# A change to a kernel

A Trainium2 kernel in Tile for eight cores. Each change is traced through the code before it is run; then its result is given, and at the end why.

## The reference

~~~python
import numpy as np
import jax
import jax.numpy as jnp
def _softmax(x, axis=-1):
    return jax.nn.softmax(x, axis=axis)
def _gelu(x):
    return jax.nn.gelu(x, approximate=True)
def _silu(x):
    return jax.nn.silu(x)
def _sigmoid(x):
    return jax.nn.sigmoid(x)
def _layernorm(x, axis=-1, eps=1e-05):
    m = jnp.mean(x, axis=axis, keepdims=True)
    v = jnp.var(x, axis=axis, keepdims=True)
    return (x - m) / jnp.sqrt(v + eps)
def _scatter_add(tgt, idx, src, axis=0):
    return tgt.at[idx].add(src)
def _segment_sum(src, seg, n):
    return jax.ops.segment_sum(src, seg, n)
kernel_name = 'mk_seq_postln_d1_jaxref_r8_70a1f8'
def setup_float32(seed: int=0):
    np.random.seed(seed)
    _w = jnp.asarray
    def _L0_attn_setup():
        import jax, jax.numpy as jnp
        import numpy as np
        LN_EPS = 1e-05
        key = jax.random.key(0)
        ks = jax.random.split(key, 5)
        B, S, E, H = (4, 128, 128, 16)
        sd = E ** (-0.5)
        return {'x': jax.random.normal(ks[0], (B, S, E), jnp.float32), 'Wq': jax.random.normal(ks[1], (E, E), jnp.float32) * sd, 'Wk': jax.random.normal(ks[2], (E, E), jnp.float32) * sd, 'Wv': jax.random.normal(ks[3], (E, E), jnp.float32) * sd, 'bias_table': jax.random.normal(ks[4], (2 * S - 1, H), jnp.float32) * 0.02, 'ln_gamma': jnp.ones((E,), jnp.float32), 'ln_beta': jnp.zeros((E,), jnp.float32)}
    _L0_attn_in = _L0_attn_setup()
    def _L0_ffn_setup():
        import jax, jax.numpy as jnp
        import numpy as np
        B, T, D, FF, E, TOP_K = (8, 256, 128, 512, 8, 2)
        key = jax.random.key(0)
        kx, kr, k1, k2 = jax.random.split(key, 4)
        x = jax.random.normal(kx, (B, T, D), dtype=jnp.float32)
        Wr = jax.random.normal(kr, (E, D), dtype=jnp.float32) * 0.02
        W1 = jax.random.normal(k1, (E, D, FF), dtype=jnp.float32) * 0.02
        W2 = jax.random.normal(k2, (E, FF, D), dtype=jnp.float32) * 0.02
        return {'x': x, 'Wr': Wr, 'W1': W1, 'W2': W2}
    _L0_ffn_in = _L0_ffn_setup()
    _d = {'L0_attn_x': _L0_attn_in['x'], 'L0_attn_Wq': _L0_attn_in['Wq'], 'L0_attn_Wk': _L0_attn_in['Wk'], 'L0_attn_Wv': _L0_attn_in['Wv'], 'L0_attn_bias_table': _L0_attn_in['bias_table'], 'L0_attn_ln_gamma': _L0_attn_in['ln_gamma'], 'L0_attn_ln_beta': _L0_attn_in['ln_beta'], 'L0_ffn_Wr': _L0_ffn_in['Wr'], 'L0_ffn_W1': _L0_ffn_in['W1'], 'L0_ffn_W2': _L0_ffn_in['W2']}
    _x0 = _d['L0_attn_x']
    _d['L0_attn_x'] = jax.random.normal(jax.random.fold_in(jax.random.key(0), 1), (2, 1024, 128), dtype=_x0.dtype)
    del _x0
    return _d
def reference_float32(L0_attn_x, L0_attn_Wq, L0_attn_Wk, L0_attn_Wv, L0_attn_bias_table, L0_attn_ln_gamma, L0_attn_ln_beta, L0_ffn_Wr, L0_ffn_W1, L0_ffn_W2):
    def _L0_attn_ref(x, Wq, Wk, Wv, bias_table, ln_gamma, ln_beta):
        import jax, jax.numpy as jnp
        import numpy as np
        LN_EPS = 1e-05
        B, S, E = x.shape
        H = bias_table.shape[1]
        d = E // H
        scale = E ** (-0.5)
        q = (x @ Wq.T).reshape(B, S, H, d).transpose(0, 2, 1, 3)
        k = (x @ Wk.T).reshape(B, S, H, d).transpose(0, 2, 1, 3)
        v = (x @ Wv.T).reshape(B, S, H, d).transpose(0, 2, 1, 3)
        attn = jax.nn.softmax(jnp.einsum('bhsd,bhtd->bhst', q, k) * scale, axis=-1)
        rel_idx = jnp.arange(S)[:, None] - jnp.arange(S)[None, :] + (S - 1)
        rel_bias = bias_table[rel_idx].transpose(2, 0, 1)
        attn = attn + rel_bias[None]
        out = jnp.einsum('bhst,bhtd->bhsd', attn, v)
        out = out.transpose(0, 2, 1, 3).reshape(B, S, E)
        mu = out.mean(-1, keepdims=True)
        var = out.var(-1, keepdims=True)
        out = (out - mu) * jax.lax.rsqrt(var + LN_EPS) * ln_gamma + ln_beta
        return out
    def _L0_ffn_ref(x, Wr, W1, W2):
        import jax, jax.numpy as jnp
        import numpy as np
        B, T, D, FF, E, TOP_K = (8, 256, 128, 512, 8, 2)
        Bs, Ts, Ds = x.shape
        Ne = Wr.shape[0]
        xf = x.reshape(-1, Ds)
        N = xf.shape[0]
        logits = xf @ Wr.T
        topk_vals, topk_idx = jax.lax.top_k(logits, TOP_K)
        w = jax.nn.softmax(topk_vals.astype(jnp.float32), axis=-1).astype(x.dtype)
        idx_flat = topk_idx.reshape(-1)
        w_flat = w.reshape(-1)
        sort_idx = jnp.argsort(idx_flat)
        rev = sort_idx // TOP_K
        sw = w_flat[sort_idx]
        perm = xf[rev]
        S = perm.shape[0]
        chunks = perm.reshape(Ne, S // Ne, Ds)
        h = jax.nn.gelu(jnp.einsum('ecd,edf->ecf', chunks, W1), approximate=False)
        eo = jnp.einsum('ecf,efd->ecd', h, W2).reshape(S, Ds)
        out = jnp.zeros((N, Ds), dtype=x.dtype).at[rev].add(eo * sw[:, None])
        return out.reshape(Bs, Ts, Ds)
    x = L0_attn_x
    x = _layernorm(x + _L0_attn_ref(x, L0_attn_Wq, L0_attn_Wk, L0_attn_Wv, L0_attn_bias_table, L0_attn_ln_gamma, L0_attn_ln_beta), axis=-1)
    x = _layernorm(x + _L0_ffn_ref(x, L0_ffn_Wr, L0_ffn_W1, L0_ffn_W2), axis=-1)
    return x
_drawn_inputs = setup_float32
def setup_float32(seed=0):
    import zlib
    import numpy as np
    out = dict(_drawn_inputs(seed))
    spreads = {'L0_attn_ln_gamma': (1.0, 0.2), 'L0_attn_ln_beta': (0.0, 0.1)}
    factors = {}
    for name, (base, spread) in spreads.items():
        noise = np.random.default_rng([zlib.crc32(name.encode()), seed]).standard_normal(out[name].shape)
        drawn = base * np.exp(spread * noise) if base else spread * noise
        out[name] = jnp.asarray(drawn.astype(out[name].dtype))
    for name, factor in factors.items():
        out[name] = (out[name] * factor).astype(out[name].dtype)
    return out
def setup_inputs():
    return {k: jnp.asarray(v).astype(jnp.bfloat16) for k, v in setup_float32(0).items()}
def reference(**inputs):
    out = reference_float32(**{k: v.astype(jnp.float32) for k, v in inputs.items()})
    return jax.tree.map(lambda v: v.astype(jnp.bfloat16), out)
~~~

## The kernel

This version passes the check below. Lines that stand in the diff are not repeated here, as marked.

~~~python
import numpy as np
import ml_dtypes
import concourse.bass as bass
import concourse.tile as tile
from concourse import mybir
BF = mybir.dt.bfloat16
F32 = mybir.dt.float32
U32 = mybir.dt.uint32
ALU = mybir.AluOpType
ACTF = mybir.ActivationFunctionType
AX = mybir.AxisListType
S, E, H, DH = 1024, 128, 16, 8
NE, FF = 8, 512
KT = 8
SCALE = float(E) ** -0.5
EPS = 1e-5
def input_shard_spec():
    return {
# ... lines 19 to 33 stand in the diff
    a[:, 4:76] = np.repeat(512.0 * np.arange(9), 8)[None]
# ... lines 35 to 40 stand in the diff
    for me in range(8):
        a[me, :, 0] = float(me % 4 == 0)
        a[me, :, 1] = float(me % 4 != 0)
        for r in range(8):
            for ep in range(8):
                for e in range(8):
                    a[me, 8 * r + ep, 2 + e] = float(ep < e) + float(r < me and ep == e)
    return a
def kernel(tc, ins, outs):
    nc = tc.nc
    x = ins["L0_attn_x"]
# ... lines 52 to 98 stand in the diff
        wrT = pp.tile([128, NE], BF, name="wrT")
# ... lines 100 to 230 stand in the diff
                nc.vector.max_index(i8[:], m8[:], lgs[:])
                if8 = wk.tile([128, 2], F32, name="if8")
                nc.vector.tensor_copy(if8[:], i8[:, 0:2])
                M1 = wk.tile([128, NE], F32, name="M1")
                M2 = wk.tile([128, NE], F32, name="M2")
# ... lines 236 to 305 stand in the diff
~~~

## The check

Each version is built for the chip and then run in the instruction-level simulator with its race detector on. The run must end, and the outputs must be finite and agree with the reference within bounds. A version can fail by a data race, a semaphore race, a deadlock, NaN or inf, wrong values, a read of memory that it has not written, or a refusal by the build. The simulator fills memory that was never written with NaN and refuses most reads of bytes that still belong to an earlier tile. Tile gives a tile its slot at its first write; tiles of one tag take their slots in the order in which the code first writes them, while other ready work may be reordered; a deadlock over slots is found when the kernel is built.

## Change 1, to the kernel above

~~~diff
--- before.py
+++ after.py
@@ -19,15 +19,14 @@
         "L0_attn_x": ("core_a", None, None),
     }
 def _const_bf():
-    a = np.zeros((128, 4, 128), np.float32)
-    a[:, 0] = np.eye(128)
-    a[:, 3] = np.eye(128)[::-1]
+    a = np.zeros((128, 3, 128), np.float32)
     k = np.arange(128)
-    a[:, 1] = (k[:, None] < k[None, :]).astype(np.float32)
-    a[:, 2] = 1.0
-    return a.reshape(128, 512).astype(ml_dtypes.bfloat16)
+    a[:, 0] = (k[:, None] < k[None, :]).astype(np.float32)
+    a[:, 1] = 1.0
+    a[:, 2] = np.eye(128)[::-1]
+    return a.reshape(128, 384).astype(ml_dtypes.bfloat16)
 def _const_f32():
-    a = np.zeros((128, 4 + 72 + 8 + 2), np.float32)
+    a = np.zeros((128, 102), np.float32)
     e = np.arange(128)
     for m in range(4):
         a[:, m] = ((e // 8) % 4 == m)
@@ -35,6 +34,8 @@
     a[:, 76:84] = np.arange(8)[None]
     a[:, 84] = -0.5
     a[:, 85] = np.e
+    for h in range(16):
+        a[:, 86 + h] = (e // 8 == h)
     return a
 def _const_core():
     a = np.zeros((8, 128, 10), np.float32)
@@ -52,47 +53,34 @@
     bt = ins["L0_attn_bias_table"]
     out = outs[0]
     GROUPS = [list(range(8))]
+    PE, ACT, DVE, POOL = (mybir.EngineType.PE, mybir.EngineType.Activation, mybir.EngineType.DVE,
+                          mybir.EngineType.Pool)
     cbf_d = nc.inline_tensor(_const_bf(), name="cbf")
     cf_d = nc.inline_tensor(_const_f32(), name="cf32")
     cc_d = nc.inline_tensor(_const_core(), name="ccore")
-    pid = nc.sync.partition_id()
-    qoff = nc.sync.snap((pid % 4) * 256, min_val=0, max_val=768)
     with tc.sbuf_pool(name="persist", bufs=1) as pp, \
          tc.sbuf_pool(name="ptp", bufs=3) as ptp, \
-         tc.sbuf_pool(name="work", bufs=2) as wk:
+         tc.sbuf_pool(name="work", bufs=2) as wk, \
+         tc.psum_pool(name="ps", bufs=1) as ps:
+        S = ps.tile([128, 6, 512], F32, name="S")
+        A = ps.tile([128, 512], F32, name="A")
+        M = ps.tile([128, 512], F32, name="M")
         xb = pp.tile([128, KT, E], BF, name="xb")
         xq = pp.tile([128, 2, E], BF, name="xq")
         wqkv = pp.tile([128, 3, E], BF, name="wqkv")
-        cbf = pp.tile([128, 4, 128], BF, name="cbf_s")
-        cf = pp.tile([128, 86], F32, name="cf_s")
+        cbf = pp.tile([128, 3, 128], BF, name="cbf_s")
+        idt = pp.tile([128, 128], BF, name="idt")
+        cf = pp.tile([128, 102], F32, name="cf_s")
         ccore = pp.tile([128, 10], F32, name="cc_s")
-        U = pp.tile([128, 256, H], BF, name="U")
+        U = pp.tile([128, 257, H], BF, name="U")
+        Ut = pp.tile([128, H, 2, 129], BF, name="Ut")
         cb = pp.tile([128, H], BF, name="cb")
-        ext = nc.dram_tensor("bias_ext", [383, H], BF)
+        ext = nc.dram_tensor("bias_ext", [511, H], BF)
         wr = pp.tile([NE, E], BF, name="wr")
         w1 = pp.tile([128, NE, FF], BF, name="w1")
         w2 = pp.tile([128, NE, 4, E], BF, name="w2")
         gam = pp.tile([128, E], BF, name="gam")
         bet = pp.tile([128, E], BF, name="bet")
-        nc.sync.dma_start(out=cbf[:], in_=cbf_d[:, :].rearrange("p (a b) -> p a b", a=4))
-        nc.sync.dma_start(out=xb[:], in_=x[0].rearrange("(j p) e -> p j e", p=128))
-        for i, n in enumerate(["L0_attn_Wq", "L0_attn_Wk", "L0_attn_Wv"]):
-            nc.gpsimd.dma_start(out=wqkv[:, i], in_=ins[n][:, :])
-        nc.sync.dma_start(out=xq[:], in_=x[0, bass.ds(qoff, 256)].rearrange("(t p) e -> p t e", p=128))
-        nc.gpsimd.dma_start(out=cf[:], in_=cf_d[:, :])
-        nc.sync.dma_start(out=ccore[:], in_=cc_d[bass.ds(pid, 1)].rearrange("o p f -> (o p) f"))
-        nc.sync.dma_start(out=ext[0:255], in_=bt[:, :])
-        nc.sync.dma_start(out=ext[255:383], in_=bass.AP(bt, 254 * H, [[0, 128], [1, H]]))
-        nc.sync.dma_start(out=U[:].rearrange("p m h -> p (m h)"), in_=bass.AP(ext, 0, [[H, 128], [1, 256 * H]]))
-        nc.gpsimd.dma_start(out=cb[:], in_=bass.AP(bt, 254 * H, [[0, 128], [1, H]]))
-        nc.gpsimd.dma_start(out=wr[:], in_=ins["L0_ffn_Wr"][:, :])
-        nc.gpsimd.dma_start(out=gam[:], in_=ins["L0_attn_ln_gamma"][:].partition_broadcast(128))
-        nc.gpsimd.dma_start(out=bet[:], in_=ins["L0_attn_ln_beta"][:].partition_broadcast(128))
-        nc.sync.dma_start(out=w1[:], in_=ins["L0_ffn_W1"][:].rearrange("e d f -> d e f"))
-        nc.sync.dma_start(out=w2[:], in_=ins["L0_ffn_W2"][:].rearrange("e (j p) d -> p e j d", p=128))
-        ident = cbf[:, 0]
-        tri = cbf[:, 1]
-        ones = cbf[:, 2]
         xT = pp.tile([128, KT, 128], BF, name="xT")
         xqT = pp.tile([128, 2, 128], BF, name="xqT")
         wT = pp.tile([128, 3, 128], BF, name="wT")
@@ -100,131 +88,184 @@
         kT = pp.tile([128, KT, 128], BF, name="kT")
         qm = pp.tile([128, 2, 4, 128], BF, name="qm")
         vaug = pp.tile([128, KT, H, 9], BF, name="vaug")
-        nc.gpsimd.memset(vaug[:, :, :, 8:9], 1.0)
-        with tc.psum_pool(name="ps0", bufs=1) as ps0:
-            tw = ps0.tile([128, 4, 128], BF, name="tw")
-            for i in range(3):
-                nc.tensor.transpose(tw[:, i], wqkv[:, i], ident)
-            nc.tensor.transpose(tw[:, 3, 0:NE], wr[:], ident[0:NE, 0:NE])
-            nc.vector.tensor_copy(wT[:], tw[:, 0:3])
-            nc.vector.tensor_copy(wrT[:], tw[:, 3, 0:NE])
-            tx = ps0.tile([128, KT, 128], BF, name="tx")
-            for j in range(KT):
-                nc.tensor.transpose(tx[:, j], xb[:, j], ident)
-            nc.vector.tensor_copy(xT[:, 0:4], tx[:, 0:4])
-            nc.scalar.copy(xT[:, 4:8], tx[:, 4:8])
-            txq = ps0.tile([128, 2, 128], BF, name="txq")
-            for t in range(2):
-                nc.tensor.transpose(txq[:, t], xq[:, t], ident)
-            nc.vector.tensor_copy(xqT[:], txq[:])
-            kp = ps0.tile([128, KT, 128], F32, name="kp")
-            for hh in range(2):
-                nc.tensor.matmul(kp[:, 4 * hh:4 * hh + 4], wT[:, 1], xT[:, 4 * hh:4 * hh + 4], start=True, stop=True)
-            nc.vector.tensor_copy(kT[:, 0:4], kp[:, 0:4])
-            nc.scalar.copy(kT[:, 4:8], kp[:, 4:8])
-            qp = ps0.tile([128, 2, 128], F32, name="qp")
-            nc.tensor.matmul(qp[:], wT[:, 0], xqT[:], start=True, stop=True)
-            for m in range(4):
-                nc.vector.tensor_scalar(qm[:, :, m], qp[:], cf[:, m:m + 1], None, op0=ALU.mult)
-            vp = ps0.tile([128, KT, 128], F32, name="vp")
-            for j in range(KT):
-                nc.tensor.matmul(vp[:, j], xT[:, j], wT[:, 2], start=True, stop=True)
-            for hh in range(2):
-                nc.vector.tensor_copy(vaug[:, 4 * hh:4 * hh + 4, :, 0:8],
-                                      vp[:, 4 * hh:4 * hh + 4].rearrange("p j (h d) -> p j h d", d=8))
         vgr = pp.tile([128, 2, H, 8], BF, name="vgr")
-        vng = pp.tile([128, 2, H, 8], BF, name="vng")
+        vcb = pp.tile([128, KT, H, 8], BF, name="vcb")
         bias = pp.tile([128, 2, H, 8], F32, name="bias")
-        nc.vector.tensor_scalar(vng[:], vaug[:, 6:8, :, 0:8], ccore[:, 1:2], None, op0=ALU.mult)
-        with tc.psum_pool(name="ps1", bufs=1) as ps1:
-            vr = ps1.tile([128, 2, H, 8], F32, name="vr")
-            for j in range(2):
-                nc.tensor.matmul(vr[:, j], cbf[:, 3], vaug[:, 6 + j, :, 0:8], start=True, stop=True)
-            nc.vector.tensor_scalar(vgr[:], vr[:], ccore[:, 0:1], None, op0=ALU.mult)
-            bc = ps1.tile([128, 2, H, 8], F32, name="bc")
-            bo = ps1.tile([128, 2, H, 8], F32, name="bo")
-            for t in range(2):
-                srcs = [vaug[:, j, :, 0:8] for j in range(6)]
-                srcs += [vng[:, 0], vng[:, 1]] if t == 0 else [vaug[:, 6, :, 0:8], vng[:, 1]]
-                for j in range(8):
-                    nc.tensor.matmul(bc[:, t], ones, srcs[j], start=(j == 0), stop=(j == 7))
-            first = True
-            for h in range(H):
-                nc.tensor.matmul(bo[:, 0, h], U[:, 128:256, h], vgr[:, 0, h], start=first, stop=True, skip_group_check=True)
-                first = False
-                nc.tensor.matmul(bo[:, 0, h], U[:, 0:128, h], vgr[:, 1, h], start=False, stop=True, skip_group_check=True)
-                nc.tensor.matmul(bo[:, 1, h], U[:, 128:256, h], vgr[:, 1, h], start=False, stop=True, skip_group_check=True)
-            for t in range(2):
-                nc.vector.tensor_tensor(bias[:, t], bc[:, t], cb[:].unsqueeze(2).to_broadcast([128, H, 8]), op=ALU.mult)
-            nc.vector.tensor_tensor(bias[:], bias[:], bo[:], op=ALU.add)
         xbeta = pp.tile([128, 2, E], F32, name="xbeta")
-        for t in range(2):
-            nc.gpsimd.tensor_tensor(xbeta[:, t], xq[:, t], bet[:], op=ALU.add)
-        attn_ps = []
         x1 = pp.tile([128, 2, E], F32, name="x1")
         x1b = pp.tile([128, 2, E], BF, name="x1b")
         x1T = pp.tile([128, 2, 128], BF, name="x1T")
         Msel = pp.tile([128, 2, NE], BF, name="Msel")
         wsel = pp.tile([128, 2, NE], F32, name="wsel")
-        def ln_stats(src, tag):
-            st = wk.tile([128, 6], F32, name="st_" + tag)
-            mv = wk.tile([128, 2], F32, name="mv_" + tag)
-            rs = wk.tile([128, 1], F32, name="rs_" + tag)
-            nc.vector.bn_stats(st[:], src)
-            nc.vector.bn_aggr(mv[:], st[:])
-            ve = wk.tile([128, 1], F32, name="ve_" + tag)
-            nc.vector.tensor_scalar(ve[:], mv[:, 1:2], EPS, None, op0=ALU.add)
-            nc.gpsimd.tensor_tensor(rs[:], ve[:], cf[:, 84:85], op=ALU.pow)
-            return mv, rs
-        with tc.psum_pool(name="psS", bufs=2) as psS, tc.psum_pool(name="psA", bufs=1) as psA, \
-             tc.psum_pool(name="psT", bufs=1) as psT:
-            for qt in range(2):
-                acc = psA.tile([128, H, 9], F32, name=f"acc{qt}")
-                units = [(kt, jp) for kt in range(KT) for jp in range(2)]
-                pts = {}
-                def scores(u):
-                    kt, jp = units[u]
-                    sc = psS.tile([128, 2, 512], F32, name="sc")
-                    for jj in range(2):
-                        j = 2 * jp + jj
-                        nc.tensor.matmul(sc[:, jj], kT[32 * j:32 * j + 32, kt],
-                                         qm[32 * j:32 * j + 32, qt], start=True, stop=True)
-                    pt = ptp.tile([128, 8, 128], BF, name="pt")
-                    nc.scalar.activation(pt[:], sc[:].rearrange("p a (m q) -> p (a m) q", m=4), ACTF.Exp, scale=SCALE)
-                    pts[u] = pt
-                def av(u):
-                    kt, jp = units[u]
-                    pt = pts.pop(u)
-                    for hh in range(8):
-                        h = 8 * jp + hh
-                        nc.tensor.matmul(acc[:, h], pt[:, hh], vaug[:, kt, h],
-                                         start=(u == 0 and hh == 0), stop=True, skip_group_check=True)
-                scores(0)
-                for u in range(1, len(units)):
-                    scores(u)
-                    av(u - 1)
-                av(len(units) - 1)
+        osend = pp.tile([128, 2, E], BF, name="osend")
+        orecv = pp.tile([128, 8, 2, E], BF, name="orecv")
+        cnt_s = pp.tile([8, 1], F32, name="cnt_s")
+        cnt_r = pp.tile([64, 1], F32, name="cnt_r")
+        wch = pp.tile([128, 2, 8], F32, name="wch")
+        zero_b = pp.tile([128, 128], BF, name="zero_b")
+        with tc.manual_schedule(engines={mybir.EngineType.SP, ACT, POOL}):
+            xv = x[0].rearrange("(a p i) e -> p a i e", a=4, i=2)
+            xbv = xb[:].rearrange("p (a i) e -> p a i e", i=2)
+            nc.sync.dma_start(out=wqkv[:, 1], in_=ins["L0_attn_Wk"][:, :])
+            nc.scalar.dma_start(out=xbv[:, 0:2], in_=xv[:, 0:2])
+            pid = nc.sync.partition_id()
+            qoff = nc.sync.snap((pid % 4) * 256, min_val=0, max_val=768)
+            nc.sync.dma_start(out=xq[:], in_=x[0, bass.ds(qoff, 256)].rearrange("(p t) e -> p t e", t=2))
+            nc.scalar.dma_start(out=xbv[:, 2:4], in_=xv[:, 2:4])
+            nc.scalar.dma_start(out=wqkv[:, 0], in_=ins["L0_attn_Wq"][:, :])
+            nc.scalar.dma_start(out=wqkv[:, 2], in_=ins["L0_attn_Wv"][:, :])
+            nc.scalar.dma_start(out=cf[:], in_=cf_d[:, :])
+            nc.gpsimd.memset(zero_b[:], 0.0)
+            nc.gpsimd.affine_select(out=idt[:], in_=zero_b[:], pattern=[[-1, 128]], compare_op=ALU.not_equal,
+                                    fill=1.0, base=0, channel_multiplier=1)
+            nc.gpsimd.memset(vaug[:, :, :, 8:9], 1.0)
+            nc.gpsimd.dma_start(out=ext[0:255], in_=bt[:, :])
+            nc.gpsimd.dma_start(out=ext[255:511], in_=bass.AP(bt, 254 * H, [[0, 256], [1, H]]))
+            nc.gpsimd.dma_start(out=cb[:], in_=bass.AP(bt, 254 * H, [[0, 128], [1, H]]))
+            nc.gpsimd.dma_start(out=wr[:], in_=ins["L0_ffn_Wr"][:, :])
+            nc.gpsimd.dma_start(out=gam[:], in_=ins["L0_attn_ln_gamma"][:].partition_broadcast(128))
+            nc.gpsimd.dma_start(out=bet[:], in_=ins["L0_attn_ln_beta"][:].partition_broadcast(128))
+            nc.sync.dma_start(out=ccore[:], in_=cc_d[bass.ds(pid, 1)].rearrange("o p f -> (o p) f"))
+            nc.sync.dma_start(out=cbf[:], in_=cbf_d[:, :].rearrange("p (a b) -> p a b", a=3))
+            nc.sync.dma_start(out=U[:].rearrange("p m h -> p (m h)"), in_=bass.AP(ext, 0, [[2 * H, 128], [1, 257 * H]]))
+            nc.sync.dma_start(out=w1[:], in_=ins["L0_ffn_W1"][:].rearrange("e d f -> d e f"))
+            nc.sync.dma_start(out=w2[:], in_=ins["L0_ffn_W2"][:].rearrange("e (j p) d -> p e j d", p=128))
+        ident = idt[:]
+        tri = cbf[:, 0]
+        ones = cbf[:, 1]
+        flip = cbf[:, 2]
+        Mb = M[:].bitcast(BF)
+        bps = M[:, 0:256].rearrange("p (t h d) -> p t h d", t=2, d=8)
+        vr = M[:, 256:512].rearrange("p (i c) -> p i c", i=2)
+        tp = Mb[:, 512:640]
+        wrp = Mb[:, 720:728]
+        cntp = M[0:8, 340:341]
+        pos = M[:, 344:360].rearrange("p (t e) -> p t e", t=2)
+        zps = M[:, 0:256].rearrange("p (t c) -> p t c", t=2)
+        def lgp(qt):
+            return M[:, 320 + 8 * qt:328 + 8 * qt]
+        with tc.manual_schedule(engines={PE, ACT, DVE, POOL}):
+            Ab = A[:].bitcast(BF)
+            tw = Ab[:, 0:384].rearrange("p (i c) -> p i c", i=3)
+            tx = S[:, 0].bitcast(BF).rearrange("p (k c) -> p k c", k=KT)
+            txq = Mb[:, 0:256].rearrange("p (t c) -> p t c", t=2)
+            kp = S[:, 1:3].rearrange("p b (k c) -> p (b k) c", c=128)
+            qp = S[:, 3, 0:256].rearrange("p (t c) -> p t c", t=2)
+            vp = S[:, 4:6].rearrange("p b (k c) -> p (b k) c", c=128)
+            nc.tensor.transpose(tw[:, 1], wqkv[:, 1], ident)
+            nc.vector.tensor_copy(wT[:, 1], tw[:, 1])
+            for j in range(4):
+                nc.tensor.transpose(tx[:, j], xb[:, j], ident)
+            nc.vector.tensor_copy(xT[:, 0:4], tx[:, 0:4])
+            for j in range(4, 8):
+                nc.tensor.transpose(tx[:, j], xb[:, j], ident)
+            nc.scalar.copy(xT[:, 4:8], tx[:, 4:8])
+            nc.tensor.matmul(kp[:, 0:4], wT[:, 1], xT[:, 0:4], start=True, stop=True)
+            nc.tensor.transpose(tw[:, 0], wqkv[:, 0], ident)
+            nc.vector.tensor_copy(wT[:, 0], tw[:, 0])
+            for t in range(2):
+                nc.tensor.transpose(txq[:, t], xq[:, t], ident)
+            nc.vector.tensor_copy(xqT[:], txq[:])
+            nc.scalar.copy(kT[:, 0:4], kp[:, 0:4])
+            nc.tensor.matmul(qp, wT[:, 0], xqT[:], start=True, stop=True)
+            nc.tensor.transpose(tw[:, 2], wqkv[:, 2], ident)
+            nc.tensor.matmul(kp[:, 4:8], wT[:, 1], xT[:, 4:8], start=True, stop=True)
+            def mask_q(qt):
+                nc.vector.tensor_tensor(qm[:, qt], qp[:, qt].unsqueeze(1).to_broadcast([128, 4, 128]),
+                                        cf[:, 0:4].unsqueeze(2).to_broadcast([128, 4, 128]), op=ALU.mult)
+            mask_q(0)
+            nc.vector.tensor_copy(wT[:, 2], tw[:, 2])
+            for j in range(KT):
+                nc.tensor.matmul(vp[:, j], xT[:, j], wT[:, 2], start=True, stop=True)
+            steps = [(qt, kt, j) for qt in range(2) for kt in range(KT) for j in range(4)]
+            sizes = [2] + [3] * 20 + [2]
+            groups, o = [], 0
+            for n in sizes:
+                groups.append(steps[o:o + n])
+                o += n
+            NG = len(groups)
+            pts = {}
+            acc = A[:, 0:288].rearrange("p (t h c) -> p t h c", t=2, c=9)
+            def scores(g):
+                b0 = 3 * (g % 2)
+                n = len(groups[g])
+                for i, (qt, kt, j) in enumerate(groups[g]):
+                    nc.tensor.matmul(S[:, b0 + i], kT[32 * j:32 * j + 32, kt], qm[32 * j:32 * j + 32, qt],
+                                     start=True, stop=True)
+                pt = ptp.tile([128, 12, 128], BF, name="pt")
+                nc.scalar.activation(pt[:, 0:4 * n], S[:, b0:b0 + n].rearrange("p b (m q) -> p (b m) q", m=4),
+                                     ACTF.Exp, scale=SCALE)
+                pts[g] = pt
+            def av(g):
+                pt = pts.pop(g)
+                for i, (qt, kt, j) in enumerate(groups[g]):
+                    for m in range(4):
+                        h = 4 * j + m
+                        nc.tensor.matmul(acc[:, qt, h], pt[:, 4 * i + m], vaug[:, kt, h],
+                                         start=(g == 0 and i == 0 and m == 0), stop=True, skip_group_check=True)
+            def vevac(hh):
+                nc.vector.tensor_copy(vaug[:, 4 * hh:4 * hh + 4, :, 0:8],
+                                      vp[:, 4 * hh:4 * hh + 4].rearrange("p j (h d) -> p j h d", d=8))
+            def wr_prep():
+                nc.tensor.transpose(wrp, wr[:], ident[0:NE, 0:NE])
+                nc.vector.tensor_copy(wrT[:], wrp)
+            def vr_prep():
+                for i in range(2):
+                    nc.tensor.matmul(vr[:, i], flip, vaug[:, 6 + i, :, 0:8], start=True, stop=True)
+                nc.vector.tensor_scalar(vgr[:].rearrange("p i h d -> p i (h d)"), vr, ccore[:, 0:1], None, op0=ALU.mult)
+            def vcb_prep():
+                nc.vector.tensor_tensor(vcb[:], vaug[:, :, :, 0:8],
+                                        cb[:].unsqueeze(1).unsqueeze(3).to_broadcast([128, KT, H, 8]), op=ALU.mult)
+                nc.vector.tensor_scalar(vcb[:, 6:8], vcb[:, 6:8], ccore[:, 1:2], None, op0=ALU.mult)
+            def ut_prep(h0, n, eng):
+                eng.tensor_copy(Ut[:, h0:h0 + n, 0], U[:, 0:257:2, h0:h0 + n].rearrange("p m h -> p h m"))
+                eng.tensor_copy(Ut[:, h0:h0 + n, 1, 0:128], U[:, 1:257:2, h0:h0 + n].rearrange("p m h -> p h m"))
+            def bias_const():
+                for t in range(2):
+                    for j in range(KT):
+                        nc.tensor.matmul(bps[:, t], ones, vcb[:, j], start=(t == 0 and j == 0), stop=True,
+                                         skip_group_check=True)
+            def bias_heads(hs):
+                for h in hs:
+                    for t in range(2):
+                        for i in range(2):
+                            o = t + 1 - i
+                            nc.tensor.matmul(bps[:, t, h], Ut[:, h, o % 2, o // 2:o // 2 + 128], vgr[:, i, h],
+                                             start=False, stop=True, skip_group_check=True)
+            def bias_out():
+                nc.vector.tensor_copy(bias[:], bps)
+            def ln_stats(src, tag):
+                st = wk.tile([128, 6], F32, name="st_" + tag)
+                mv = wk.tile([128, 2], F32, name="mv_" + tag)
+                rs = wk.tile([128, 1], F32, name="rs_" + tag)
+                nc.vector.bn_stats(st[:], src)
+                nc.vector.bn_aggr(mv[:], st[:])
+                ve = wk.tile([128, 1], F32, name="ve_" + tag)
+                nc.vector.tensor_scalar(ve[:], mv[:, 1:2], EPS, None, op0=ALU.add)
+                nc.gpsimd.tensor_tensor(rs[:], ve[:], cf[:, 84:85], op=ALU.pow)
+                return mv, rs
+            def epi_attn(qt):
                 rden = wk.tile([128, H], F32, name="rden")
-                nc.vector.reciprocal(rden[:], acc[:, :, 8])
+                nc.vector.reciprocal(rden[:], acc[:, qt, :, 8])
                 at = wk.tile([128, H, 8], F32, name="at")
-                nc.vector.tensor_tensor(at[:], acc[:, :, 0:8], rden[:].unsqueeze(2).to_broadcast([128, H, 8]), op=ALU.mult)
+                nc.vector.tensor_tensor(at[:], acc[:, qt, :, 0:8], rden[:].unsqueeze(2).to_broadcast([128, H, 8]), op=ALU.mult)
                 nc.vector.tensor_tensor(at[:], at[:], bias[:, qt], op=ALU.add)
                 atf = at[:].rearrange("p h d -> p (h d)")
                 mv, rs = ln_stats(atf, "a")
                 y = wk.tile([128, E], F32, name="y")
-                nc.vector.tensor_scalar(y[:], atf, mv[:, 0:1], rs[:], op0=ALU.subtract, op1=ALU.mult)
-                nc.vector.tensor_tensor(y[:], y[:], gam[:], op=ALU.mult)
-                nc.vector.tensor_tensor(y[:], y[:], xbeta[:, qt], op=ALU.add)
+                nc.vector.scalar_tensor_tensor(y[:], atf, mv[:, 0:1], gam[:], op0=ALU.subtract, op1=ALU.mult)
+                nc.vector.scalar_tensor_tensor(y[:], y[:], rs[:], xbeta[:, qt], op0=ALU.mult, op1=ALU.add)
                 mv, rs = ln_stats(y[:], "b")
                 nc.vector.tensor_scalar(x1b[:, qt], y[:], mv[:, 0:1], rs[:], op0=ALU.subtract, op1=ALU.mult)
-                nc.vector.tensor_scalar(x1[:, qt], y[:], mv[:, 0:1], rs[:], op0=ALU.subtract, op1=ALU.mult)
-                tp = psT.tile([128, 128], BF, name="tp")
-                nc.tensor.transpose(tp[:], x1b[:, qt], ident)
-                nc.vector.tensor_copy(x1T[:, qt], tp[:])
-                lg = psT.tile([128, NE], F32, name="lg")
-                nc.tensor.matmul(lg[:], x1T[:, qt], wrT[:], start=True, stop=True)
+                return y, mv, rs
+            def epi_tp(qt):
+                nc.tensor.transpose(tp, x1b[:, qt], ident)
+                nc.vector.tensor_copy(x1T[:, qt], tp)
+            def epi_lg(qt):
+                nc.tensor.matmul(lgp(qt), x1T[:, qt], wrT[:], start=True, stop=True)
+            def epi_sel(qt):
                 lgs = wk.tile([128, NE], F32, name="lgs")
-                nc.vector.tensor_copy(lgs[:], lg[:])
+                nc.vector.tensor_copy(lgs[:], lgp(qt))
                 m8 = wk.tile([128, 8], F32, name="m8")
                 i8 = wk.tile([128, 8], U32, name="i8")
                 nc.vector.max(m8[:], lgs[:])
@@ -236,70 +277,145 @@
                 nc.vector.tensor_scalar(M1[:], cf[:, 76:84], if8[:, 0:1], None, op0=ALU.is_equal)
                 nc.vector.tensor_scalar(M2[:], cf[:, 76:84], if8[:, 1:2], None, op0=ALU.is_equal)
                 nc.vector.tensor_tensor(Msel[:, qt], M1[:], M2[:], op=ALU.add)
+                return m8, M1, M2
+            def epi_w(qt, y, mv, rs, m8, M1, M2):
                 dd = wk.tile([128, 1], F32, name="dd")
                 nc.vector.tensor_tensor(dd[:], m8[:, 1:2], m8[:, 0:1], op=ALU.subtract)
                 ed = wk.tile([128, 1], F32, name="ed")
                 nc.gpsimd.tensor_tensor(ed[:], cf[:, 85:86], dd[:], op=ALU.pow)
+                nc.vector.tensor_scalar(x1[:, qt], y[:], mv[:, 0:1], rs[:], op0=ALU.subtract, op1=ALU.mult)
                 w01 = wk.tile([128, 2], F32, name="w01")
                 nc.vector.tensor_scalar(w01[:, 0:1], ed[:], 1.0, None, op0=ALU.add)
                 nc.vector.reciprocal(w01[:, 0:1], w01[:, 0:1])
                 nc.vector.tensor_tensor(w01[:, 1:2], w01[:, 0:1], ed[:], op=ALU.mult)
                 nc.vector.tensor_scalar(wsel[:, qt], M1[:], w01[:, 0:1], None, op0=ALU.mult)
                 nc.vector.scalar_tensor_tensor(wsel[:, qt], M2[:], w01[:, 1:2], wsel[:, qt], op0=ALU.mult, op1=ALU.add)
-        osend = pp.tile([128, 2, E], BF, name="osend")
-        orecv = pp.tile([128, 8, 2, E], BF, name="orecv")
-        cnt_s = pp.tile([8, 1], F32, name="cnt_s")
-        cnt_r = pp.tile([64, 1], F32, name="cnt_r")
-        wch = pp.tile([128, 2, 8], F32, name="wch")
-        with tc.psum_pool(name="psC", bufs=1) as psC, tc.psum_pool(name="psH", bufs=2) as psH, \
-             tc.psum_pool(name="psY", bufs=2) as psY:
-            cntp = psC.tile([8, 1], F32, name="cntp")
+            st = {}
+            def run(g):
+                if g == 0:
+                    vevac(1)
+                    mask_q(1)
+                elif g == 1:
+                    wr_prep()
+                elif g == 2:
+                    vr_prep()
+                elif g == 3:
+                    vcb_prep()
+                    for t in range(2):
+                        nc.gpsimd.tensor_tensor(xbeta[:, t], xq[:, t], bet[:], op=ALU.add)
+                elif g == 4:
+                    bias_const()
+                    for h in range(0, 10, 2):
+                        ut_prep(h, 2, nc.vector)
+                    for h in range(10, 16, 2):
+                        ut_prep(h, 2, nc.gpsimd)
+                elif g in (7, 8, 9, 10):
+                    bias_heads(range(4 * (g - 7), 4 * (g - 7) + 4))
+                    if g == 10:
+                        bias_out()
+                        st[0] = epi_attn(0)
+                elif g == 15:
+                    epi_tp(0)
+                elif g == 16:
+                    epi_lg(0)
+                    r = epi_sel(0)
+                    epi_w(0, *st[0], *r)
+            scores(0)
+            nc.scalar.copy(kT[:, 4:8], kp[:, 4:8])
+            vevac(0)
+            scores(1)
+            for g in range(NG):
+                if g + 2 < NG:
+                    if g == 0:
+                        run(0)
+                    scores(g + 2)
+                av(g)
+                if g:
+                    run(g)
+            hss = {}
+            Y = [S[:, 4], S[:, 5], A[:], S[:, 4]]
+            def ffn1(t, ep):
+                b0 = 2 * (ep % 2)
+                hp = S[:, b0:b0 + 2].rearrange("p b (f q) -> p b f q", f=4)
+                for ee in range(2):
+                    for f in range(4):
+                        nc.tensor.matmul(hp[:, ee, f], w1[:, 2 * ep + ee, 128 * f:128 * f + 128], x1T[:, t],
+                                         start=True, stop=True)
+                hs = pp.tile([128, 2, 4, 128], BF, name=f"hs{t}{ep}")
+                nc.scalar.activation(hs[:], hp, ACTF.Gelu)
+                hss[t, ep] = hs
+            def ffn2(t, ep):
+                yb = Y[2 * t + ep // 2].rearrange("p (e c) -> p e c", e=4)
+                hs = hss[t, ep]
+                for ee in range(2):
+                    for f in range(4):
+                        nc.tensor.matmul(yb[:, 2 * (ep % 2) + ee], hs[:, ee, f], w2[:, 2 * ep + ee, f],
+                                         start=(ep % 2 == 0 and ee == 0 and f == 0), stop=True, skip_group_check=True)
+            prods = {}
+            def comb(t, half):
+                yb = Y[2 * t + half].rearrange("p (e c) -> p e c", e=4)
+                pr = pp.tile([128, 4, 128], BF, name=f"pr{t}{half}")
+                nc.vector.tensor_tensor(pr[:], yb, wch[:, t, 4 * half:4 * half + 4].unsqueeze(2).to_broadcast([128, 4, 128]),
+                                        op=ALU.mult)
+                for e in range(4):
+                    nc.tensor.matmul(zps[:, t], ident, pr[:, e], start=(t == 0 and half == 0 and e == 0), stop=True,
+                                     skip_group_check=True)
+            def final(t):
+                z = pp.tile([128, E], F32, name=f"z{t}")
+                nc.vector.tensor_tensor(z[:], zps[:, t], x1[:, t], op=ALU.add)
+                mv, rs = ln_stats(z[:], "c")
+                nc.vector.tensor_scalar(osend[:, t], z[:], mv[:, 0:1], rs[:], op0=ALU.subtract, op1=ALU.mult)
+            st[1] = epi_attn(1)
+            ffn1(0, 0)
+            ffn1(0, 1)
+            ffn2(0, 0)
+            ffn1(0, 2)
+            ffn2(0, 1)
+            ffn1(0, 3)
+            ffn2(0, 2)
+            epi_tp(1)
+            epi_lg(1)
+            r = epi_sel(1)
+            ffn1(1, 0)
             for t in range(2):
-                nc.tensor.matmul(cntp[:], Msel[:, t], ones[:, 0:1], start=(t == 0), stop=(t == 1))
-            nc.vector.tensor_copy(cnt_s[:], cntp[:])
+                nc.tensor.matmul(cntp, Msel[:, t], ones[:, 0:1], start=(t == 0), stop=(t == 1))
+            nc.vector.tensor_copy(cnt_s[:], cntp)
             with tc.collective(replica_groups=GROUPS, shared_outs=[cnt_r[:]], sems=1) as cc:
                 inc = cc.remote_dma_broadcast_einops(cnt_r[:], cnt_s[:], remote_sem=cc.sems[0],
                                                      repeat="R p f -> S (R p) f")
                 cc.wait_inc(cc.sems[0], inc, acquire=[cnt_r[:]])
             base = pp.tile([64, 8], BF, name="base")
+            Mall = pp.tile([128, 8], BF, name="Mall")
+            nc.vector.tensor_tensor(Mall[:], Msel[:, 0], Msel[:, 1], op=ALU.add)
+            epi_w(1, *st[1], *r)
             nc.vector.tensor_scalar(base[:], ccore[0:64, 2:10], cnt_r[:], None, op0=ALU.mult)
-            pos = psC.tile([128, 2, 8], F32, name="pos")
-            nc.tensor.matmul(pos[:, 0], tri, Msel[:, 0], start=True, stop=False, skip_group_check=True)
-            nc.tensor.matmul(pos[:, 1], ones, Msel[:, 0], start=False, stop=False, skip_group_check=True)
-            nc.tensor.matmul(pos[:, 1], tri, Msel[:, 1], start=False, stop=False, skip_group_check=True)
-            for t in range(2):
-                nc.tensor.matmul(pos[:, t], ones[0:64], base[:], start=False, stop=True, skip_group_check=True)
-            for t in range(2):
-                G = wk.tile([128, 9, 8], F32, name="G")
-                nc.vector.tensor_tensor(G[:], pos[:, t].unsqueeze(1).to_broadcast([128, 9, 8]),
-                                        cf[:, 4:76].rearrange("p (c e) -> p c e", c=9), op=ALU.is_ge)
-                nc.vector.tensor_tensor(G[:], G[:], wsel[:, t].unsqueeze(1).to_broadcast([128, 9, 8]), op=ALU.mult)
-                R9 = wk.tile([128, 9], F32, name="R9")
-                nc.vector.tensor_reduce(R9[:], G[:], axis=AX.X, op=ALU.add)
-                nc.vector.tensor_tensor(wch[:, t], R9[:, 0:8], R9[:, 1:9], op=ALU.subtract)
-            for t in range(2):
-                z = pp.tile([128, E], F32, name=f"z{t}")
-                for ep in range(4):
-                    hp = psH.tile([128, 2, 4, 128], F32, name="hp")
-                    for ee in range(2):
-                        for f in range(4):
-                            nc.tensor.matmul(hp[:, ee, f], w1[:, 2 * ep + ee, 128 * f:128 * f + 128], x1T[:, t],
-                                             start=True, stop=True)
-                    hs = ptp.tile([128, 2, 4, 128], BF, name="hs")
-                    nc.scalar.activation(hs[:], hp[:], ACTF.Gelu)
-                    yp = psY.tile([128, 2, 128], F32, name="yp")
-                    for ee in range(2):
-                        for f in range(4):
-                            nc.tensor.matmul(yp[:, ee], hs[:, ee, f], w2[:, 2 * ep + ee, f],
-                                             start=(f == 0), stop=(f == 3))
-                    for ee in range(2):
-                        e = 2 * ep + ee
-                        nc.vector.scalar_tensor_tensor(z[:], yp[:, ee], wch[:, t, e:e + 1],
-                                                       x1[:, t] if e == 0 else z[:], op0=ALU.mult, op1=ALU.add)
-                mv, rs = ln_stats(z[:], "c")
-                nc.vector.tensor_scalar(osend[:, t], z[:], mv[:, 0:1], rs[:], op0=ALU.subtract, op1=ALU.mult)
+            ffn1(1, 1)
+            nc.tensor.matmul(pos, tri, Mall[:].unsqueeze(1).to_broadcast([128, 2, 8]), start=True, stop=False, skip_group_check=True)
+            nc.tensor.matmul(pos[:, 1], ident, Msel[:, 0], start=False, stop=False, skip_group_check=True)
+            ffn2(0, 3)
+            ffn2(1, 0)
+            ffn1(1, 2)
+            nc.tensor.matmul(pos, ones[0:64], base[:].unsqueeze(1).to_broadcast([64, 2, 8]), start=False, stop=True, skip_group_check=True)
+            ffn2(1, 1)
+            ffn1(1, 3)
+            G = wk.tile([128, 2, 9, 8], F32, name="G")
+            nc.vector.tensor_tensor(G[:], pos.unsqueeze(2).to_broadcast([128, 2, 9, 8]),
+                                    cf[:, 4:76].rearrange("p (c e) -> p c e", c=9).unsqueeze(1).to_broadcast([128, 2, 9, 8]),
+                                    op=ALU.is_ge)
+            nc.vector.tensor_tensor(G[:], G[:], wsel[:].unsqueeze(2).to_broadcast([128, 2, 9, 8]), op=ALU.mult)
+            R9 = wk.tile([128, 2, 9], F32, name="R9")
+            nc.vector.tensor_reduce(R9[:], G[:], axis=AX.X, op=ALU.add)
+            nc.vector.tensor_tensor(wch[:], R9[:, :, 0:8], R9[:, :, 1:9], op=ALU.subtract)
+            comb(0, 0)
+            comb(0, 1)
+            final(0)
+            ffn2(1, 2)
+            comb(1, 0)
+            ffn2(1, 3)
+            comb(1, 1)
+            final(1)
         with tc.collective(replica_groups=GROUPS, shared_outs=[orecv[:]], sems=1) as cc:
             inc = cc.remote_dma_broadcast_einops(orecv[:], osend[:], remote_sem=cc.sems[0],
                                                  repeat="R p t f -> S p R t f")
             cc.wait_inc(cc.sems[0], inc, acquire=[orecv[:]])
-        nc.sync.dma_start(out=out[:].rearrange("b (c t p) e -> p (b c) t e", t=2, p=128), in_=orecv[:])
+        nc.sync.dma_start(out=out[:].rearrange("b (c p t) e -> p (b c) t e", t=2, p=128), in_=orecv[:])
~~~

### Trace

1. The diff in order.
- `_const_bf`: 3 planes (tri, ones, flip), no identity.
- `_const_f32`: 102 columns, 86..101 new.
- Declarations: PSUM tiles `S` (6 banks), `A` (1), `M` (1); `idt`, `Ut`, `vcb`, `zero_b` added; `U` 257 wide; `ext` 511 rows.
- Loads move into a manual schedule over SP, ACT and Pool; token order becomes `2p+i`.
- Projections use views of `S`, `A`, `M`: `tx` bank S0, `kp` S1-S2, `qp` S3, `vp` S4-S5, `tw` in A, `txq` in M.
- Attention: 64 steps in 22 groups, scores in S0-S2 or S3-S5 by parity; `run(g)` places side work.
- Bias from `Ut`/`vcb` in `M`; epilogue split in pieces.
- FFN: `hp` in S0-S3, `Y` in S4, S5, A, S4; `comb`/`zps` in `M`; output rearrange `p t`.

2. Constants. `a.reshape(128, 384)` is 3*128, and the load has `a=3`. In `_const_f32`, 86+16 = 102, matching `cf`. `ident` now comes from `affine_select` over `zero_b`: where p - col is nonzero the zero stays, elsewhere 1.0 is filled, which gives an identity. `zero_b` is memset first. No fault.

3. `ext` and `U`. Rows 0:255 and 255:511 are both written. The `U` read starts at row 2p and takes 257 rows, so the last row is 2*127+256 = 510, inside 511. `Ut[:, :, 0]` receives 129 entries (0:257:2) and `Ut[:, :, 1, 0:128]` receives 128. `bias_heads` uses o = t+1-i in {0,1,2}: o=1 reads plane 1 at 0:128, o=2 reads plane 0 at 1:129. The unwritten `Ut[..., 1, 128]` is never read.

4. Token order. `xv` gives row 256a+2p+i, `xq` gives 2p+t, and the output uses `(c p t)`; these agree. For `pos`, token 2p+t has the tokens of lower p, counted by `tri` against `Mall`, plus slot 0 of the same p through `ident` when t=1. Correct.

5. Bank views at the projection stage. `vp = S[:, 4:6]` with 128 columns per tile puts `vp[:, 0:4]` in S4 and `vp[:, 4:8]` in S5. `qp = S[:, 3, 0:256]` puts `qp[:, 0]` at S3 columns 0:128 and `qp[:, 1]` at 128:256. Who reads these, and when? `mask_q(0)` reads `qp[:, 0]` before the attention. `vevac(0)` reads S4. `mask_q(1)` and `vevac(1)` appear only under `if g == 0` in `run`.

6. Is everything in S3-S5 read before scores take those banks? The issue order in the text is:
`scores(0)`, `nc.scalar.copy(kT[:, 4:8], kp[:, 4:8])`, `vevac(0)`, `scores(1)`, then in the loop at g=0 `run(0)`, `scores(2)`, `av(0)`.
`scores(0)`: b0 = 3*(0%2) = 0, n = 2, banks S0 and S1. `tx` and `kp[:, 0:4]` were already copied out, and `kp[:, 4:8]` sits in S2, untouched. That call is sound.
`scores(1)`: b0 = 3*(1%2) = 3 and n = `sizes[1]` = 3. `groups[1]` is (0,0,2), (0,0,3), (0,1,0). The matmuls write `S[:, 3]`, `S[:, 4]`, `S[:, 5]`, each 4*128 = 512 columns with `start=True`, so each whole bank is overwritten.
S4 is safe, since `vevac(0)` is traced earlier. S3 still holds `qp[:, 1]` and S5 still holds `vp[:, 4:8]`; neither has been read.

7. What follows. `run(0)` comes after `scores(1)`. `vevac(1)` copies S5 into `vaug[:, 4:8, :, 0:8]`: these are now raw scores of step (0,1,0), not values. `mask_q(1)` multiplies S3 columns 128:256 by the masks into `qm[:, 1]`: these are raw scores of step (0,0,2), not queries of the second query tile. Could the order be rescued? Tile takes its dependencies from the traced order, so these reads are read-after-write on the `scores(1)` matmuls and wait for them. PE and DVE are also named in `tc.manual_schedule(engines={PE, ACT, DVE, POOL})`. The overwrite is thus ordered, and no unordered pair arises from it.

8. Size of the damage. `av` for kt = 4..7 multiplies half of the probabilities by false values; the denominator column 8 is a memset 1.0 and stays right. `vr_prep` reads `vaug[:, 6 + i]` and `vcb_prep` reads all of `vaug`, so the bias term is wrong too. The second query tile has wrong scores throughout. The attention output passes through a layer norm, which brings the error to order one, and routing changes with it. Finite? Raw scores are sums of 8 products of roughly unit numbers. For `qm[:, 1]` the next products are perhaps ten or so, times SCALE 0.088, so Exp does not overflow; `ve` stays positive for `pow`.

9. Accumulation flags elsewhere. `acc` in A gets `start` once, at g=0; other columns find their bits clear and overwrite, as the Trainium skill's PSUM page states for disjoint columns. `tw` is read before that. Groups 0..10 cover 2+30 = 32 steps, so `epi_attn(0)` at g=10 sees all of qt=0. `bps` starts at g=4 and ends at g=10; `wr_prep`, `vr_prep` precede it and `epi_tp(0)` at 15 follows it, so no start in M cuts it. `zps` starts at `comb(0, 0)`, after `pos` is complete and read into `G`. Nothing breaks here.

10. Slots and operand rules. `ptp` has 3 buffers: `scores(g+2)` needs the slot freed by `av(g-1)`, traced earlier. `y` and `mv_b` of `epi_attn` live at most two at a time. Each two-input DVE operation takes at most one PSUM operand (`qp` with `cf`, `acc` with `rden`, `zps` with `x1`). Pool's `ut_prep` and `pow` touch only SBUF. PSUM is 6+1+1 = 8 banks, exactly full. `Y[3]` reuses S4 after `comb(0, 0)` has read it.

11. Weighing. One certain fault stands: `scores(1)` destroys `qp[:, 1]` and `vp[:, 4:8]` before `run(0)` reads them, on every schedule. The bytes are written and belong to the same tile `S`, so no memory guard applies, and the accesses are ordered. How the builder treats the collective within the manual schedule is not shown by the printed lines. The forecast is a run to the end with finite outputs far from the reference.

Verdict before the run: it gives wrong values (chance of passing: 4 in 100).

### Result

The version gave wrong values.

~~~text
AssertionError: relative error 8.896362e-01 > 2e-2
assert 0.8896361748082602 < 0.02
~~~

## Trying a fix

Steps 6 and 7 already locate the fault: `scores(1)` overwrites `qp[:, 1]` and `vp[:, 4:8]` before `run(0)` reads them. The message's 8.896362e-01 against 2e-2 is that damage. The repair traces `run(0)` before `scores(1)`; moving the call keeps banks and grouping.

~~~diff
--- before.py
+++ after.py
@@ -324,9 +324,8 @@
             nc.scalar.copy(kT[:, 4:8], kp[:, 4:8])
             vevac(0)
+            run(0)
             scores(1)
             for g in range(NG):
                 if g + 2 < NG:
-                    if g == 0:
-                        run(0)
                     scores(g + 2)
                 av(g)
~~~

With `run(0)` first, `vevac(1)` reads S5 and `mask_q(1)` reads S3 while they still hold projections, and the score matmuls wait for both reads. No tile, slot or bank is added, and neither call needs anything from `scores(1)`. The remaining risk is a numeric slip in the bias, routing or FFN parts that the large error hid; the index arithmetic and start flags there check out, so a pass is likely. Chance of passing: 93 in 100.

The patched version passed the check.

The pass confirms that reading S3 and S5 before `scores(1)` cures the fault; it also bears out the forecast that no second slip was hidden. It does not show chip behaviour, since the patched version was not run on a chip. The layout and grouping of the change stay, and the printed lines show no other place to mend.

## Why change 1 failed

The rule comes from the code's own order: PSUM views cut from one tile `S` share its bytes, and Tile orders accesses as they are traced, so a late read gets the new bytes. In the first kernel `qp` and `vp` were separate `ps0` tiles, and their reads are all traced before the first score matmul. A chip would be harmed too: the PSUM page of the Trainium skill has a `first_mm` matmul overwrite its outputs.

The trace in hindsight. Step 6 decided it, by numbering the banks of `scores(1)`; step 7 followed the late reads. Both hold. The recount agrees: sizes sum to 2 + 60 + 2 = 64, and groups 0 to 10 hold 32 steps.

The result settles that the run ends with finite outputs, as step 8 estimated from rough magnitudes. The doubt in step 11 about the collective inside the manual schedule is also settled: the failing version reached the comparison, and the patched version keeps that collective and passes.

To carry over. When separate PSUM tiles become views of one persistent tile, list for each bank of each view its last read, and check that it is traced before the first write that reuses that bank, with bank numbers worked out for the prefetched groups.
